# A change to a kernel

A Trainium2 kernel in Tile. Each change is traced through the code before it is run; then its result is given, and at the end why.

## The inputs

From the reference program:

~~~python
kernel_name = 'mk_gnn_resnorm_d1_gnn_r8_99b27d'
_drawn_inputs = setup_inputs
def setup_inputs(seed: int=0):
    np.random.seed(seed)
    _w = jnp.asarray
    def _rec_inputs():
        import jax
        import jax.numpy as jnp
        _gk = jax.random.key(seed)
        x = -0.0003713 + 1 * jax.random.normal(jax.random.fold_in(_gk, 1), (6250, 128), jnp.float32)
        _s = jax.random.randint(jax.random.fold_in(_gk, 2), (100000,), 0, 6250, jnp.int32)
        _d = jax.random.randint(jax.random.fold_in(_gk, 3), (100000,), 0, 6250, jnp.int32)
        _loop = jnp.arange(6250, dtype=jnp.int32)
        src = jnp.concatenate([_s, _d, _loop])
        dst = jnp.concatenate([_d, _s, _loop])
        _o = jnp.argsort(dst, stable=True)
        src = src[_o]
        dst = dst[_o]
        edge_attr_128 = 5.93493e-05 + 1.00006 * jax.random.normal(jax.random.fold_in(_gk, 11), (206250, 128), jnp.float32)
        return (x, src, dst, edge_attr_128)
    x, src, dst, edge_attr_128 = _rec_inputs()
    def _L0_gnn_setup():
        import jax, jax.numpy as jnp
        import numpy as np
        N_NODES = 12500
        N_EDGES = 75000
        HIDDEN = 128
        key = jax.random.key(seed)
        ks = jax.random.split(key, 12)
        s = 0.05
        x = jax.random.normal(ks[0], (N_NODES, HIDDEN), dtype=jnp.float32)
        edge_index = jax.random.randint(ks[1], (2, N_EDGES), 0, N_NODES, dtype=jnp.int64)
        edge_features = jax.random.normal(ks[2], (N_EDGES, HIDDEN), dtype=jnp.float32)
        global_feat = jax.random.normal(ks[3], (1, HIDDEN), dtype=jnp.float32)
        W_c = jax.random.normal(ks[4], (3 * HIDDEN, HIDDEN), dtype=jnp.float32) * s
        b_c = jnp.zeros((HIDDEN,), dtype=jnp.float32)
        W1 = jax.random.normal(ks[5], (HIDDEN, HIDDEN), dtype=jnp.float32) * s
        b1 = jnp.zeros((HIDDEN,), dtype=jnp.float32)
        W2 = jax.random.normal(ks[6], (HIDDEN, HIDDEN), dtype=jnp.float32) * s
        b2 = jnp.zeros((HIDDEN,), dtype=jnp.float32)
        W3 = jax.random.normal(ks[7], (HIDDEN, HIDDEN), dtype=jnp.float32) * s
        b3 = jnp.zeros((HIDDEN,), dtype=jnp.float32)
        return {'x': x, 'edge_index': edge_index, 'edge_features': edge_features, 'global_feat': global_feat, 'W_c': W_c, 'b_c': b_c, 'W1': W1, 'b1': b1, 'W2': W2, 'b2': b2, 'W3': W3, 'b3': b3}
    _L0_gnn_all = _L0_gnn_setup()
    _L0_gnn_in = {k: v for k, v in _L0_gnn_all.items() if k in ('global_feat', 'W_c', 'b_c', 'W1', 'b1', 'W2', 'b2', 'W3', 'b3')}
    del _L0_gnn_all
    return {'x': x, 'src': src, 'dst': dst, 'edge_attr_128': edge_attr_128, 'L0_gnn_global_feat': _L0_gnn_in['global_feat'], 'L0_gnn_W_c': _L0_gnn_in['W_c'], 'L0_gnn_b_c': _L0_gnn_in['b_c'], 'L0_gnn_W1': _L0_gnn_in['W1'], 'L0_gnn_b1': _L0_gnn_in['b1'], 'L0_gnn_W2': _L0_gnn_in['W2'], 'L0_gnn_b2': _L0_gnn_in['b2'], 'L0_gnn_W3': _L0_gnn_in['W3'], 'L0_gnn_b3': _L0_gnn_in['b3']}
def setup_inputs(seed=0):
    import zlib
    import numpy as np
    out = dict(_drawn_inputs(seed))
    spreads = {'L0_gnn_b_c': (0.0, 0.8),
     'L0_gnn_b1': (0.0, 0.8),
     'L0_gnn_b2': (0.0, 0.303),
     'L0_gnn_b3': (0.0, 0.1)}
    factors = {}
    for name, (base, spread) in spreads.items():
        noise = np.random.default_rng([zlib.crc32(name.encode()), seed]).standard_normal(out[name].shape)
        drawn = base * np.exp(spread * noise) if base else spread * noise
        out[name] = jnp.asarray(drawn.astype(out[name].dtype))
    for name, factor in factors.items():
        out[name] = (out[name] * factor).astype(out[name].dtype)
    return out
~~~

## The kernel

This version passes the check below. Parts that the changes do not touch are left out, as marked.

~~~python
from contextlib import ExitStack
import concourse.bass as bass
import concourse.tile as tile
from concourse import mybir
from concourse._compat import with_exitstack
F32 = mybir.dt.float32
BF16 = mybir.dt.bfloat16
I32 = mybir.dt.int32
I16 = mybir.dt.int16
U8 = mybir.dt.uint8
AF = mybir.ActivationFunctionType
ALU = mybir.AluOpType
DVE = mybir.EngineType.DVE
PSUM = bass.MemoryType.PSUM
P = 128
# ... lines 16 to 22 stand in the diff
QUAD = 4
PAIRS = LOAD_COLS // 2
THREE = 3
# ... lines 26 to 29 left out
CHUNK_ROWS = 1024
PLACES = 2
FILL = 4
# ... lines 33 to 43 stand in the diff
def kernel_body(
    ctx: ExitStack,
    tc: tile.TileContext,
# ... lines 47 to 59 left out
):
    nc = tc.nc
    N, D = x.shape
    E = edge_attr.shape[0]
    assert D == P and E >= P
    NB = N // BL + 1
    TB = sum(g[0] for g in GROUPS)
    NC = 2 * TB
    KB = QUAD * (NB + 1)
# ... lines 69 to 73 left out
    W = D + 1
    groups = []
    s0 = c0 = 0
    for n, (pairs, size, sub) in enumerate(GROUPS):
        c1 = TC if n == len(GROUPS) - 1 else min(TC, c0 + size)
        s1 = s0 + pairs
        rows = (c1 - c0) * P + (s1 - s0) * 2 * P
        nsc = (rows + NB * (sub * P - 1)) // (sub * P)
        groups.append((c0, c1, sub, nsc, s0, s1))
        c0, s0 = c1, s1
# ... lines 84 to 87 left out
    C_MAX = max(max(g[1] - g[0], 2 * (g[5] - g[4])) for g in groups)
    B_MAX = max(g[5] - g[4] for g in groups)
    Q_MAX = 2 * B_MAX // QUAD
    assert Q_MAX <= 128
    const = ctx.enter_context(tc.tile_pool(name="const", bufs=1))
    dram = ctx.enter_context(tc.tile_pool(name="dram", bufs=1, space=bass.MemoryType.DRAM))
# ... lines 94 to 118 left out
    z_x = dram.tile([P, N], F32, name="z_x")
    fold = const.tile([P, 2, D], F32, name="fold")
    z_bias = const.tile([P, 1], F32, name="z_bias")
# ... lines 122 to 129 left out
    def put_dma(engine, out, in_):
        ins = engine.dma_start(out, in_).ins
        if put["last"] is not None:
            tc.add_manual_dep(ins, put["last"].name, NO_SYNC, reason="one order of all transfers")
        put["last"] = ins
    def rows_dma(out, in_):
        for _ in range(2):
# ... lines 137 to 139 left out
    def sync_dma(out, in_):
        put_dma(nc.sync, out, in_)
    def node_rows_of(pool, n0, n, bufs=2):
        t = pool.tile([P, 4, D], F32, name="x_sb", bufs=bufs)
        if n // P:
            sync_dma(t[:, :n // P, :],
                             x[n0:n0 + n // P * P, :].rearrange("(b p) d -> p b d", p=P))
        if n % P:
            sync_dma(t[:n % P, n // P, :], x[n0 + n // P * P:n0 + n, :])
        return t
    with ExitStack() as phase:
        keep = phase.enter_context(tc.tile_pool(name="keep", bufs=1))
# ... lines 152 to 160 stand in the diff
        iota_ps = ps.tile([P, BL], F32, name="iota_ps")
        nc.vector.tensor_copy(iota_ps, iota_f[:, :BL])
        src_i = keep.tile([P, TC], I32, name="src_i")
# ... lines 164 to 167 left out
        pair_i = keep.tile([PN, NC], I32, name="pair_i")
# ... lines 169 to 174 left out
        same_h = keep.tile([KB, KB], BF16, name="same_h")
        earlier_h = keep.tile([KB, KB], BF16, name="earlier_h")
        minus = keep.tile([KB, KB], F32, name="minus")
# ... lines 178 to 183 left out
        def scratch(name):
            return per.tile([P, STEP * (NB + 1)], F32, name=name, bufs=1)
# ... lines 186 to 195 left out
        def node_codes(g):
            c0, c1, _, _, s0, s1 = groups[g]
            if c1 > c0:
                part, node, wrap = whole_nodes(src_i[:, c0:c1], c1 - c0)
# ... lines 200 to 211 left out
            if s1 > s0:
                a, b = 2 * s0, 2 * s1
                part, node, wrap = whole_nodes(pair_i[:, a:b], b - a)
# ... lines 215 to 221 left out
        def fill_rows(g):
            if g >= G:
                return []
            place = place_of[g]
            r0, r1 = filled_to[place], max(filled_to[place], rows_of[g])
            filled_to[place] = r1
            def one(r):
                k = min(FILL, (r1 - r) // P)
                sync_dma(
                    places[place][r:r + P * k, :].rearrange("(p k) c -> p (k c)", p=P),
                    fill[:, :k * W])
            return [lambda r=r: one(r) for r in range(r0, r1, P * FILL)]
        offs_of, pos_of, slot_of, pair_of = {}, {}, {}, {}
        def positions(g):
            c0, c1, sub, nsc, s0, s1 = groups[g]
            sc = sub * P
            steps = []
# ... lines 239 to 251 stand in the diff
                a, b = parts[k]
                n = b - a
                flat = hots_p.tile([P, NB * PART_COLS], BF16, name="ib")[:, :NB * n]
                ib = flat.rearrange("p (b g) -> p b g", b=NB)
                in_block[k] = flat, ib
# ... lines 257 to 267 stand in the diff
            def count_set(t):
                ib = pairs_in.tile([PN, STEP, NB + 1], BF16, name="pair_ib")
                in_set[t] = ib
                cols = slice(2 * s0 + t, 2 * s0 + t + STEP)
                nc.vector.tensor_tensor(
                    ib, pair_block[:, cols].unsqueeze(2).to_broadcast([PN, STEP, NB + 1]),
                    iota_ps[:PN, :NB + 1].unsqueeze(1).to_broadcast([PN, STEP, NB + 1]),
                    op=ALU.is_equal)
                small = whole(ps.tile([P, 4, P], F32, name="small", bufs=2))
                small_of[t] = small
                for q in range(per_set):
                    nc.tensor.matmul(
                        small[:KB, 500 + q:501 + q],
                        ib[:, q * QUAD:(q + 1) * QUAD].rearrange("p t b -> p (t b)"),
                        ones_h[:PN, :1], start=True, stop=True)
            def even_set(t):
                q0 = t // QUAD
                even_i = per.tile([KB, per_set], I32, name="even_i")
                small = small_of[t]
# ... lines 287 to 303 stand in the diff
                for q in range(per_set):
                    nc.tensor.matmul(
                        pr[:, q * QUAD * NB:(q + 1) * QUAD * NB], ones_h[:KB, :PN],
                        spread[:, q].rearrange("k (t b) -> k t b", b=NB + 1)[:, :, :NB],
                        start=False, stop=(q == per_set - 1))
            def slot_set(t):
                nc.vector.tensor_reduce(
                    slot_of[g][:PN, t:t + STEP],
                    small_of.pop(t)[:PN, :STEP * NB].rearrange("p (t b) -> p t b", b=NB),
                    axis=mybir.AxisListType.X, op=ALU.max)
# ... lines 314 to 330 stand in the diff
                                 start=True, stop=True)
            def all_sets3():
                got["all"] = per.tile([P, NB], F32, name="all")
                nc.vector.tensor_copy(got["all"], small_of.pop("all")[:, 256:256 + NB])
            def goals():
                small = whole(ps.tile([P, 4, P], F32, name="small", bufs=2))
                small_of["goals"] = small
                goal = per.tile([1, QUAD, NB + 1], F32, name="goal")
                nc.vector.tensor_copy(goal[:, :, :NB],
                                      got["next"][:1].unsqueeze(1).to_broadcast([1, QUAD, NB]))
                nc.vector.memset(goal[:, :, NB:], FAR)
                nc.tensor.matmul(small[:KB, :1], goal.rearrange("p t b -> p (t b)"),
                                 ones[:1, :1], start=True, stop=True)
            def goals2():
                small = small_of["goals"]
# ... lines 346 to 354 stand in the diff
                half_i = per.tile([KB, 3, Q_MAX], I32, name="half_i", bufs=1)
                jump = per.tile([KB, Q_MAX, 2, QUAD], BF16, name="jump")
                nc.vector.tensor_scalar(half_i[:, 0, :quads], by, 0.5, None, op0=ALU.mult)
                nc.vector.tensor_scalar(half_i[:, 1, :quads], half_i[:, 0, :quads], 8, None,
                                        op0=ALU.arith_shift_right)
                nc.vector.tensor_scalar(half_i[:, 2, :quads], half_i[:, 0, :quads], 255, None,
                                        op0=ALU.bitwise_and)
                for h in range(2):
                    nc.vector.tensor_tensor(
                        jump[:, :quads, h],
                        quad_of[:, h].unsqueeze(1).to_broadcast([KB, quads, QUAD]),
                        half_i[:, 1 + h, :quads].unsqueeze(2).to_broadcast([KB, quads, QUAD]),
                        op=ALU.mult)
                got["jump"] = jump
            def pair_set(t):
                q0 = t // QUAD
# ... lines 371 to 377 stand in the diff
                for q in range(per_set):
                    for h in range(2):
                        nc.tensor.matmul(small[:, q * QUAD:(q + 1) * QUAD], past[:, q],
                                         got["jump"][:, q0 + q, h], start=(h == 0), stop=(h == 1))
            def pair_set2(t):
                at = small_of.pop(("pair", t))[:, :STEP].rearrange("p (b two) -> p b two", two=2)
                for n in range(2):
                    rows = slice(64 * n, 64 * n + 64)
                    nc.vector.tensor_scalar(pair_of[g][rows, t // 2:(t + STEP) // 2],
                                            at[rows, :, n], half_p[rows], None, op0=ALU.add)
            def count2(k):
                if k == 0:
                    small = ps.tile([P, 4, P], F32, name="small", bufs=2)
                    got["sum"] = by_col(small.rearrange("p a b -> p (a b)"))
                n = parts[k][1] - parts[k][0]
                for j0 in range(0, n, POS_COLS):
                    j1 = min(n, j0 + POS_COLS)
# ... lines 395 to 397 left out
            def totals():
# ... lines 399 to 406 left out
                begin = per.tile([2, NB], BF16, name="begin")
# ... lines 408 to 412 left out
                    nc.vector.tensor_add(size_f, size_f, got["all"])
# ... lines 414 to 457 left out
            def place(k, j0, j1):
                m = j1 - j0
                pr = by_col(ps.tile([P, 4, P], F32, name="small", bufs=2)
                            .rearrange("p a b -> p (a b)"))[:, :, :m]
# ... lines 462 to 466 left out
                nc.tensor.matmul(pr, scale_h,
                                 got["begin"].unsqueeze(2).to_broadcast([2, NB, m]),
                                 start=False, stop=True)
                got[k, j0] = pr
            def place2(k, j0, j1):
                a = parts[k][0]
                m = j1 - j0
                at = by_col(scratch("first")[:, :512])[:, :, :m]
# ... lines 475 to 481 stand in the diff
                end_t = per.tile([NB, 1], F32, name="end_t")
                nc.tensor.transpose(small[:NB, 0, :], got["end"], ident)
                nc.vector.tensor_copy(end_t, small[:NB, 0, :1])
                ended = per.tile([NB, NSC_MAX], F32, name="ended")
                nc.vector.tensor_scalar(ended[:, :nsc], chunk_i[:, :nsc], end_t, None,
                                        op0=ALU.is_ge)
                offs = per.tile([1, NSC_MAX], I32, name="offs", bufs=4)
                offs_of[g] = offs
                flat = ps.tile([P, 4, P], F32, name="small", bufs=2).rearrange("p a b -> p (a b)")
                nc.tensor.matmul(flat[:1, :nsc], ones[:NB, :1], ended[:, :nsc],
                                 start=True, stop=True)
# ... lines 493 to 509 stand in the diff
                    steps.append(all_sets3)
                if k:
                    steps.append(lambda k=k: count2(k - 1))
            if parts:
                steps.append(lambda: count2(len(parts) - 1))
            elif sets:
                steps.append(all_sets3)
            steps.append(totals)
            todo = []
# ... lines 519 to 526 left out
            if parts and todo:
                steps.append(lambda: scan(0))
                steps += todo
                todo = []
# ... lines 531 to 533 left out
            todo = []
            for k, (a, b) in enumerate(parts):
                for j0 in range(0, b - a, POS_COLS):
                    j1 = min(b - a, j0 + POS_COLS)
                    if j1 == b - a and k + 1 < len(parts):
                        steps.append(lambda k=k: scan(k + 1))
                    steps.append(lambda k=k, j0=j0, j1=j1: place(k, j0, j1))
                    todo.append(lambda k=k, j0=j0, j1=j1: place2(k, j0, j1))
                    if len(todo) > 1:
                        steps.append(todo.pop(0))
            steps += todo
            steps.append(chunk_map)
            return steps
        def reduce_steps(g):
            _, _, sub, nsc, _, _ = groups[g]
# ... lines 549 to 555 stand in the diff
                chunks[i] = t
                sync_dma(
# ... lines 558 to 570 stand in the diff
                                             bias=chunks[i][:, lo + j, D:W], scale=-1.0)
                    nc.scalar.activation(hot[:, :m], hot[:, :m], AF.Relu, bias=ones[:, :1],
                                         scale=-1.0)
                    return
                nc.vector.scalar_tensor_tensor(
                    hot[:, :m], chunks[i][:, lo:lo + m, D:W].to_broadcast([P, m, BL]),
                    code_of(g), iota_ps.unsqueeze(1).to_broadcast([P, m, BL]),
# ... lines 578 to 625 stand in the diff
                    add()
            steps.append(end)
            return steps
        def node_rows():
            steps = []
            def flat():
                return ps.tile([P, 4, P], F32, name="small", bufs=2)
            def combine():
                turn = per.tile([P, 2, D], F32, name="turn", bufs=1)
# ... lines 635 to 647 left out
            def biases():
                small = flat()
                nc.tensor.matmul(small[:, 0, :1], w_sb["w1"], c_bias, start=True, stop=True)
                nc.vector.tensor_add(z_bias, small[:, 0, :1], cols[:, 1:2])
                nc.vector.tensor_scalar(neg_b2, cols[:, 2:3], -1.0, None, op0=ALU.mult)
                b2_all = per.tile([P, P], F32, name="b2_all", bufs=1)
                nc.vector.tensor_scalar(b2_all, ones, cols[:, 2:3], None, op0=ALU.mult)
                small = flat()
# ... lines 656 to 685 stand in the diff
            plain = [(g, "row", c, min(LOAD_COLS, min(b, T) - c), P)
                     for c in range(a, min(b, T), LOAD_COLS)]
            if R and b == TC:
                plain.append((g, "row", T, 1, R))
            pairs = [(g, "pair", t, min(PAIRS, s1 - t), P) for t in range(s0, s1, PAIRS)]
            mixed = sorted([((k + 0.5) / len(l), l[0][1], l[k]) for l in (plain, pairs) if l
                            for k in range(len(l))])
            pieces += [m[2] for m in mixed]
        rows_at, sets_at = {}, {}
        def load_rows(i):
            if i >= len(pieces):
                return
            g, kind, c, k, r = pieces[i]
            if kind == "pair":
                two = rows_p.tile([P, LOAD_COLS, W], F32, name="rows")
                rows_dma(two[:PN, :2 * k, :D],
                         edge_attr[:E0, :].rearrange("(p t) d -> p t d",
                                                     p=PN)[:, 2 * c:2 * (c + k), :])
                rows_at[i] = two
                return
            rows = rows_p.tile([P, LOAD_COLS, W], F32, name="rows")
            rows_at[i] = rows
            if r == P:
                rows_dma(
                    rows[:, :k, :D],
                    edge_attr[E0:E0 + P * T, :].rearrange("(p t) d -> p t d",
                                                          p=P)[:, c:c + k, :])
            else:
                rows_dma(rows[:r, 0, :D], edge_attr[E0 + P * T:, :])
        def late(i):
            return pieces[i][0] > G - len(TAIL) and pieces[i][1] == "row"
        def code_rows(i, ahead):
            if i >= len(pieces) or late(i) == ahead:
                return
            g, kind, c, k, r = pieces[i]
            if kind == "pair":
                nc.scalar.copy(rows_at[i][:PN, :2 * k, D:W],
                               pair_low[:, 2 * c:2 * (c + k)].unsqueeze(2))
                return
            copy = nc.scalar.copy if ahead else nc.gpsimd.tensor_copy
            copy(rows_at[i][:r, :k, D:W], low[:r, c:c + k].unsqueeze(2))
        def units(i):
            if i >= len(pieces) or pieces[i][1] != "pair":
                return []
            k = pieces[i][3]
            return [(i, lo, min(THREE, k - lo), n) for lo in range(0, k, THREE) for n in range(2)]
        hot_of, sorted_of = {}, {}
        def compare(unit):
            i, lo, m, n = unit
            g, _, c, _, _ = pieces[i]
            slot = slot_of[g]
            hot = sort_p.tile([P, THREE, P], F32, name="sort_hot")
            hot_of[unit] = hot
            for j in range(m):
                at = 2 * (c - groups[g][4] + lo + j) + n
                nc.scalar.activation(hot[:PN, j], by_slot[:PN], AF.Abs,
                                     bias=slot[:PN, at:at + 1], scale=-1.0)
            nc.scalar.activation(hot[:PN, :m], hot[:PN, :m], AF.Relu, bias=ones[:PN, :1],
                                 scale=-1.0)
        def gather(unit):
            i, lo, m, n = unit
            hot = hot_of.pop(unit)
            out = ps.tile([P, THREE, W], F32, name="sorted", bufs=2)
            sorted_of[unit] = out
            for j in range(m):
                nc.tensor.matmul(out[:, j, :], hot[:PN, j],
                                 rows_at[i][:PN, 2 * (lo + j) + n, :], start=True, stop=True)
        def settle(unit):
            i, lo, m, n = unit
            if i not in sets_at:
                sets_at[i] = sets_p.tile([P, PAIRS, 2, W], F32, name="pairs")
            out = sorted_of.pop(unit)
# ... lines 758 to 776 stand in the diff
                rows_at.pop(i)
                rows = sets_at.pop(i)
                dst = places[place_of[g]][:rows_of[g], :].rearrange("(n two) c -> n (two c)", two=2)
                last = rows_of[g] // 2 - 1
            else:
                rows = rows_at.pop(i)
                dst = places[place_of[g]][:rows_of[g], :]
            for j in range(k):
                if kind == "pair":
                    at = pair_of[g][:, c - groups[g][4] + j:c - groups[g][4] + j + 1]
                    s = nc.gpsimd.indirect_dma_start(
                        out=dst, out_offset=bass.IndirectOffsetOnAxis(ap=at, axis=0),
                        in_=rows[:, j].rearrange("p a b -> p (a b)"), in_offset=None,
                        bounds_check=last, oob_is_err=False)
                else:
                    at = pos_of[g][:r, c - groups[g][0] + j:c - groups[g][0] + j + 1]
                    s = nc.gpsimd.indirect_dma_start(
                        out=dst, out_offset=bass.IndirectOffsetOnAxis(ap=at, axis=0),
                        in_=rows[:r, j, :], in_offset=None)
                tc.declare_no_dep(s.ins, group="scatter",
                                  reason="no two edges of a group have one position")
                tc.add_to_no_dep_group("scatter", s.ins)
        def tables():
# ... lines 800 to 802 left out
            part = part_f[:KB]
            at = per.tile([KB, 6], F32, name="at_k", bufs=1)
# ... lines 805 to 842 left out
        with tc.manual_schedule(engines={ET.PE, ET.DVE, ET.Activation, ET.SP}):
# ... lines 844 to 851 left out
            put["todo"] = fill_rows(0)
            sync_dma(src_i[:, c1:T], by_part[:, c1:])
            sync_dma(pair_i, src[:E0].rearrange("(p t) -> p t", p=PN))
            if R:
                sync_dma(src_i[:R, T:TC], src[E0 + P * T:].rearrange("(p o) -> p o", o=1))
# ... lines 857 to 869 stand in the diff
            sync_dma(wc_sb, w_c.rearrange("(k p) d -> p k d", p=P))
            for name, w in (("w1", w1), ("w2", w2), ("w3", w3)):
                sync_dma(w_sb[name], w)
# ... lines 873 to 915 stand in the diff
    ps = ctx.enter_context(tc.tile_pool(name="ps_mlp", bufs=1, space=PSUM))
    tiles = [(n0, min(4 * P, N - n0)) for n0 in range(0, N, 4 * P)]
    order = tiles[-1:] + tiles[:-1]
    parts = [order[:4]] + [order[i:i + 3] for i in range(4, len(order), 3)]
    h1, h2, sub_z, x_of = {}, {}, {}, {}
    def blocks(w):
        return [(lo, hi, r) for lo, hi, r in ((0, w // P, P), (w // P, -(-w // P), w % P))
                if lo < hi]
    def z_of(layer, n0, w):
        z = ps.tile([P, 4 * P], F32, name="z_ps", bufs=6)
# ... lines 926 to 952 left out
    def last_layer(now, n0, w):
        mv, stats, at = now["mv"], now["stats"], now["at"]
        y_ps = ps.tile([P, 4, D], F32, name="y_ps", bufs=2)
        h = h2.pop(n0)
        for q0 in range(0, w, P):
# ... lines 958 to 961 left out
        for lo, hi, r in blocks(w):
# ... lines 963 to 972 left out
    def norm(now, last):
# ... lines 974 to 981 left out
        for _ in range(3):
# ... lines 983 to 985 left out
        if last:
            minus = work.tile([P, 16], F32, name="minus")[:, :nb]
            nc.vector.scalar_tensor_tensor(minus, mv[:, :nb, 0], -1.0, g,
                                           op0=ALU.mult, op1=ALU.mult)
        for n0, w, y, at in now["done"]:
# ... lines 991 to 1005 left out
    for n0, w in order:
        zx_of[n0] = work.tile([P, 4 * P], F32, name="zx_sb", bufs=len(tiles))
        sync_dma(zx_of[n0][:, :w], z_x[:, n0:n0 + w])
    for n0, w in order:
        x_of[n0] = node_rows_of(work, n0, w, bufs=len(tiles))
        for lo, hi, r in blocks(w):
# ... lines 1012 to 1014 left out
    with tc.manual_schedule(engines={ET.PE, ET.DVE, ET.Activation, ET.SP}):
        part_of = {t: k for k, part in enumerate(parts) for t in part}
        now = None
        z_of(1, *order[0])
        for step in range(len(order) + 2):
            first, second, third = (order[k] if 0 <= k < len(order) else None
# ... lines 1021 to 1040 left out
def kernel(**inputs):
# ... lines 1042 to 1046 left out
    for name in _INS:
        a = np.ascontiguousarray(inputs[name])
        arrays[f"in_{name}"] = a
        args.append(nc.dram_tensor(f"in_{name}", a.shape, mybir.dt.from_np(a.dtype),
                                   kind="ExternalInput").ap())
    args.append(nc.dram_tensor("out_0", inputs["x"].shape, F32, kind="ExternalOutput").ap())
# ... lines 1053 to 1056 left out
~~~

## The check

Each version is built for the chip and then run in the instruction-level simulator with its race detector on. The run must end, and the outputs must be finite and agree with the reference within bounds. A version can fail by a data race, a semaphore race, a deadlock, NaN or inf, wrong values, a read of memory that it has not written, or a refusal by the build. The simulator fills memory that was never written with NaN and refuses most reads of bytes that still belong to an earlier tile. Tile gives a tile its slot at its first write; tiles of one tag take their slots in the order in which the code first writes them, while other ready work may be reordered; a deadlock over slots is found when the kernel is built.

## Change 1, to the kernel above

~~~diff
--- before.py
+++ after.py
@@ -16,7 +16,7 @@
 BL = 2 * P
 EPS = 1e-5
 GROUPS = ((0, 60, 2), (70, 50, 2), (90, 50, 2), (130, 60, 2), (140, 90, 2), (170, 80, 2),
-          (0, 160, 2), (0, 70, 2))
+          (0, 150, 2), (0, 70, 1), (0, 27, 1))
 LOAD_COLS = 6
 PN = 104
 STEP = 20
@@ -33,11 +33,12 @@
 HALF = 4
 POS_COLS = 20
 PART_COLS = 60
-AHEAD = (0.75, 0.95, None, 0.75)
+SCATTER = 1.25
+LOADED, CODED, COMPARED, GATHERED, SETTLED = 34.0, 21.0, 17.5, 14.0, 10.5
+PREP, SUM, FILLED = 0.85, 0.97, 0.75
+NODES = (2, 6)
 SUMS = 3
-LEAD = 8
-CODED = 5
-COMPARED = 4
+ROWS = 12
 TABLES = 6
 NO_SYNC = mybir.DependencyInfo(mybir.DependencyClass.NoSync, mybir.DependencyReason.SCHED_ONLY)
 @with_exitstack
@@ -152,9 +153,9 @@
         per = phase.enter_context(tc.tile_pool(name="per", bufs=2))
         hots_p = phase.enter_context(tc.tile_pool(name="in_block", bufs=3))
         pairs_in = phase.enter_context(tc.tile_pool(name="pairs_in", bufs=2))
-        rows_p = phase.enter_context(tc.tile_pool(name="rows", bufs=LEAD + 2))
-        sets_p = phase.enter_context(tc.tile_pool(name="sets", bufs=5))
-        chunks_p = phase.enter_context(tc.tile_pool(name="chunks", bufs=4))
+        rows_p = phase.enter_context(tc.tile_pool(name="rows", bufs=ROWS))
+        sets_p = phase.enter_context(tc.tile_pool(name="sets", bufs=6))
+        chunks_p = phase.enter_context(tc.tile_pool(name="chunks", bufs=5))
         sort_p = phase.enter_context(tc.tile_pool(name="sort", bufs=5))
         hots = phase.enter_context(tc.tile_pool(name="hots", bufs=4))
         ps = phase.enter_context(tc.tile_pool(name="ps", bufs=1, space=PSUM))
@@ -239,13 +240,8 @@
             sets = range(0, 2 * (s1 - s0), STEP)
             quads = 2 * (s1 - s0) // QUAD
             per_set = STEP // QUAD
-            if sets:
-                slot_of[g] = per.tile([P, 2 * B_MAX], F32, name="slot", bufs=2)
-                pair_of[g] = per.tile([P, B_MAX], I32, name="pair", bufs=2)
             parts = [(a, min(c1, a + PART_COLS)) for a in range(c0, c1, PART_COLS)]
             in_block, so_far, got = {}, {}, {}
-            pos = per.tile([P, C_MAX], I32, name="pos", bufs=3)
-            pos_of[g] = pos
             def by_col(t):
                 return t[:, :NB * POS_COLS].rearrange("p (b g) -> p b g", b=NB)
             def count(k):
@@ -257,11 +253,17 @@
                 nc.vector.tensor_tensor(
                     ib, block[:, a:b].unsqueeze(1).to_broadcast([P, NB, n]),
                     iota_ps[:, :NB].unsqueeze(2).to_broadcast([P, NB, n]), op=ALU.is_equal)
-            evens = starts = earlier = None
-            if sets:
-                evens = per.tile([KB, Q_MAX], BF16, name="evens", bufs=2)
-                starts = per.tile([KB, Q_MAX], F32, name="starts", bufs=2)
-                earlier = per.tile([KB, Q_MAX], F32, name="earlier", bufs=1)
+            own = {}
+            def opened():
+                if parts:
+                    pos_of[g] = per.tile([P, C_MAX], I32, name="pos", bufs=3)
+                if sets:
+                    slot_of[g] = per.tile([P, 2 * B_MAX], F32, name="slot", bufs=2)
+                    pair_of[g] = per.tile([P, B_MAX], I32, name="pair", bufs=2)
+                    own["evens"] = per.tile([KB, Q_MAX], BF16, name="evens", bufs=2)
+                    own["starts"] = per.tile([KB, Q_MAX], F32, name="starts", bufs=2)
+                    own["earlier"] = per.tile([KB, Q_MAX], F32, name="earlier", bufs=1)
+            steps.append(opened)
             in_set, small_of = {}, {}
             def whole(t):
                 return t.rearrange("p a b -> p (a b)")
@@ -287,17 +289,17 @@
                 nc.vector.tensor_scalar(even_i, small[:KB, 500:500 + per_set], 1.0, None,
                                         op0=ALU.add)
                 nc.vector.tensor_scalar(even_i, even_i, 510, None, op0=ALU.bitwise_and)
-                nc.vector.tensor_copy(evens[:, q0:q0 + per_set], even_i)
+                nc.vector.tensor_copy(own["evens"][:, q0:q0 + per_set], even_i)
                 nc.tensor.matmul(small[:KB, 506:506 + per_set], lower_h,
-                                 evens[:, q0:q0 + per_set], start=True, stop=True)
+                                 own["evens"][:, q0:q0 + per_set], start=True, stop=True)
             def rank_set(t):
                 q0 = t // QUAD
                 small = small_of[t]
-                nc.vector.tensor_copy(starts[:, q0:q0 + per_set], small[:KB, 506:506 + per_set])
+                nc.vector.tensor_copy(own["starts"][:, q0:q0 + per_set], small[:KB, 506:506 + per_set])
                 spread = pairs_in.tile([KB, per_set, P], BF16, name="spread")[:, :, :KB]
                 nc.vector.tensor_tensor(
                     spread, unit_h.unsqueeze(1).to_broadcast([KB, per_set, KB]),
-                    starts[:, q0:q0 + per_set].unsqueeze(2).to_broadcast([KB, per_set, KB]),
+                    own["starts"][:, q0:q0 + per_set].unsqueeze(2).to_broadcast([KB, per_set, KB]),
                     op=ALU.mult)
                 pr = small[:PN, :STEP * NB]
                 nc.tensor.matmul(pr, rank_h, in_set.pop(t)[:, :, :NB], start=True, stop=False)
@@ -314,17 +316,17 @@
             def all_sets():
                 small = whole(ps.tile([P, 4, P], F32, name="small", bufs=2))
                 small_of["all"] = small
-                nc.tensor.matmul(small[:KB, :quads], same_h, evens[:, :quads],
+                nc.tensor.matmul(small[:KB, :quads], same_h, own["evens"][:, :quads],
                                  start=True, stop=True)
-                nc.tensor.matmul(small[:KB, 128:128 + quads], earlier_h, evens[:, :quads],
+                nc.tensor.matmul(small[:KB, 128:128 + quads], earlier_h, own["evens"][:, :quads],
                                  start=True, stop=True)
             def all_sets2():
                 small = small_of["all"]
                 total = per.tile([KB, Q_MAX], F32, name="total", bufs=1)
                 nc.vector.tensor_tensor_scan(total[:, :quads], ones[:KB, :quads],
                                              small[:KB, :quads], 0.0, op0=ALU.mult, op1=ALU.add)
-                nc.vector.tensor_sub(earlier[:, :quads], total[:, :quads], small[:KB, :quads])
-                nc.vector.tensor_add(earlier[:, :quads], earlier[:, :quads],
+                nc.vector.tensor_sub(own["earlier"][:, :quads], total[:, :quads], small[:KB, :quads])
+                nc.vector.tensor_add(own["earlier"][:, :quads], own["earlier"][:, :quads],
                                      small[:KB, 128:128 + quads])
                 nc.tensor.matmul(small[:, 256:256 + NB],
                                  total[:, quads - 1:quads].to_broadcast([KB, P]), first_of,
@@ -346,9 +348,9 @@
                 base = per.tile([KB, 1], F32, name="base")
                 nc.vector.tensor_copy(base, small[:KB, :1])
                 nc.vector.scalar_tensor_tensor(
-                    earlier[:, :quads], earlier[:, :quads], base, starts[:, :quads],
+                    own["earlier"][:, :quads], own["earlier"][:, :quads], base, own["starts"][:, :quads],
                     op0=ALU.add, op1=ALU.subtract)
-                nc.tensor.matmul(small[:KB, 128:128 + quads], minus, earlier[:, :quads],
+                nc.tensor.matmul(small[:KB, 128:128 + quads], minus, own["earlier"][:, :quads],
                                  start=True, stop=True)
             def goals3():
                 by = small_of.pop("goals")[:KB, 128:128 + quads]
@@ -371,7 +373,7 @@
                 past = pairs_in.tile([KB, per_set, P], BF16, name="spread")
                 nc.vector.tensor_tensor(
                     past, twice[:KB].unsqueeze(1).to_broadcast([KB, per_set, P]),
-                    starts[:, q0:q0 + per_set].unsqueeze(2).to_broadcast([KB, per_set, P]),
+                    own["starts"][:, q0:q0 + per_set].unsqueeze(2).to_broadcast([KB, per_set, P]),
                     op=ALU.is_ge)
                 small = whole(ps.tile([P, 4, P], F32, name="small", bufs=2))
                 small_of["pair", t] = small
@@ -475,7 +477,7 @@
                 nc.vector.tensor_mul(at, got.pop((k, j0)), in_block[k][1][:, :, j0:j1])
                 with nc.allow_low_precision("whole numbers below 2^24"):
                     nc.vector.tensor_reduce(
-                        pos[:, a - c0 + j0:a - c0 + j1], at.rearrange("p b g -> p g b"),
+                        pos_of[g][:, a - c0 + j0:a - c0 + j1], at.rearrange("p b g -> p g b"),
                         axis=mybir.AxisListType.X, op=ALU.add)
             def chunk_map():
                 small = ps.tile([P, 4, P], F32, name="small", bufs=2)
@@ -493,17 +495,19 @@
                 nc.vector.tensor_scalar(offs[:, :nsc], flat[:1, :nsc], float(NB - 1), float(BL),
                                         op0=ALU.min, op1=ALU.mult)
             for t in sets:
+                steps.append(lambda t=t: count_set(t))
                 if t:
                     steps.append(lambda t=t: rank_set(t - STEP))
-                steps.append(lambda t=t: count_set(t))
+                steps.append(lambda t=t: even_set(t))
                 if t:
                     steps.append(lambda t=t: slot_set(t - STEP))
-                steps.append(lambda t=t: even_set(t))
             if sets:
+                steps.append(lambda: None)
                 steps.append(lambda: rank_set(sets[-1]))
                 steps.append(all_sets)
                 steps.append(lambda: slot_set(sets[-1]))
                 steps.append(all_sets2)
+                steps.append(lambda: None)
             for k in range(len(parts)):
                 steps.append(lambda k=k: count(k))
                 if k == 0 and sets:
@@ -549,7 +553,9 @@
             per_load = min(8, CHUNK_ROWS // (sub * P))
             src_rows = places[place_of[g]]
             loads = [(s, min(per_load, nsc - s)) for s in range(0, nsc, per_load)]
-            chunks, hot_of = {}, {}
+            halves = [(i, lo, min(HALF, k * sub - lo)) for i, (_, k) in enumerate(loads)
+                      for lo in range(0, k * sub, HALF)]
+            chunks, hots_of = {}, {}
             def load(i):
                 s, k = loads[i]
                 t = chunks_p.tile([P, CHUNK_ROWS // P, W], F32, name="chunks")
@@ -558,13 +564,12 @@
                     t[:, :k * sub].rearrange("p (s j) c -> p s (j c)", j=sub),
                     src_rows[s * sub * P:(s + k) * sub * P, :].rearrange(
                         "(s p j) c -> p s (j c)", p=P, j=sub))
-            def match(i, lo):
-                s, k = loads[i]
-                m = min(HALF, k * sub - lo)
+            def match(n):
+                i, lo, m = halves[n]
                 hot = hots.tile([P, HALF, BL], F32, name="hot")
-                hot_of[i, lo] = hot
+                hots_of[n] = hot
                 by, of = TAIL[g - G] if g >= G - len(TAIL) else (0, 1)
-                if i % of < by:
+                if n % of < by:
                     codes = iota_f[:, int(code_of(g)):int(code_of(g)) + BL]
                     for j in range(m):
                         nc.scalar.activation(hot[:, j], codes, AF.Abs,
@@ -578,48 +583,50 @@
                     op0=ALU.subtract, op1=ALU.is_equal)
             at_of = {}
             pending = []
-            def product(i, q):
-                k = loads[i][1]
-                t = chunks[i]
-                part = ps.tile([P, 2, BL], F32, name="part", bufs=SUMS)
-                for s in range(q, min(k, q + 2)):
-                    for j in range(sub):
-                        nc.tensor.matmul(part[:, s - q, :], t[:, s * sub + j, :D],
-                                         hot_of[i, (s * sub + j) // HALF * HALF][
-                                             :, (s * sub + j) % HALF],
-                                         start=(j == 0), stop=(j == sub - 1))
-                if q + 2 >= k:
+            def product(n):
+                i, lo, m = halves[n]
+                t, hot = chunks[i], hots_of.pop(n)
+                for q in range(lo // sub, (lo + m) // sub, 2):
+                    part = ps.tile([P, 2, BL], F32, name="part", bufs=SUMS)
+                    to = min((lo + m) // sub, q + 2)
+                    for s in range(q, to):
+                        for j in range(sub):
+                            nc.tensor.matmul(part[:, s - q, :], t[:, s * sub + j, :D],
+                                             hot[:, s * sub + j - lo],
+                                             start=(j == 0), stop=(j == sub - 1))
+                    pending.append((i, q, to, part))
+                    while len(pending) > SUMS - 1:
+                        add()
+                if n + 1 == len(halves) or halves[n + 1][0] != i:
                     del chunks[i]
-                    for lo in range(0, k * sub, HALF):
-                        del hot_of[i, lo]
-                pending.append((i, q, part))
             def add():
-                i, q, part = pending.pop(0)
+                i, q, to, part = pending.pop(0)
                 s0, k = loads[i]
                 if q == 0:
                     _, at_of[i] = nc.values_load_multi_w_load_instructions(
                         offs_of[g][:, s0:s0 + k], engines=[DVE], min_val=0,
                         max_val=(NB - 1) * BL,
                         skip_runtime_bounds_check_because="it is held under the last block")
-                for s in range(q, min(k, q + 2)):
+                for s in range(q, to):
                     here = sums_t[:, bass.ds(at_of[i][s], BL)]
                     nc.vector.tensor_add(here, here, part[:, s - q, :])
-                if q + 2 >= k:
+                if to == k:
                     del at_of[i]
             steps = []
-            n = len(loads)
-            for i in range(min(2, n)):
-                steps.append(lambda i=i: load(i))
-            for i in range(n):
-                def one(i=i):
-                    if i + 2 < n:
-                        load(i + 2)
-                    for lo in range(0, loads[i][1] * sub, HALF):
-                        match(i, lo)
-                    for q in range(0, loads[i][1], 2):
-                        product(i, q)
-                        while len(pending) > SUMS - 1:
-                            add()
+            ahead = 3
+            def begin():
+                for i in range(min(ahead, len(loads))):
+                    load(i)
+                match(0)
+            steps.append(begin)
+            for n in range(len(halves)):
+                def one(n=n):
+                    i, lo, _ = halves[n]
+                    if lo == 0 and i + ahead < len(loads):
+                        load(i + ahead)
+                    if n + 1 < len(halves):
+                        match(n + 1)
+                    product(n)
                 steps.append(one)
             def end():
                 while pending:
@@ -656,30 +663,53 @@
                 nc.tensor.matmul(small[:, 0, :], ones[:1, :], b3_row, start=True, stop=False)
                 nc.tensor.matmul(small[:, 0, :], b2_all, w_sb["w3"], start=False, stop=True)
                 nc.vector.tensor_copy(b3_all, small[:, 0, :])
-            x_ts = {}
+            of = {}
+            blocks_at = list(range(0, -(-N // P), 4))
+            def span(b0):
+                return b0 * P, min(N, (b0 + 4) * P)
+            def fetch(b0):
+                n0, n1 = span(b0)
+                of[b0] = node_rows_of(per, n0, n1 - n0)
             def turn(b0):
-                n0, n1 = b0 * P, min(N, (b0 + 4) * P)
-                x_sb = node_rows_of(per, n0, n1 - n0)
                 turned = flat()
-                for b in range(b0, -(-n1 // P)):
+                x_sb = of.pop(b0)
+                for b in range(b0, -(-span(b0)[1] // P)):
                     r = min(P, N - b * P)
                     nc.tensor.transpose(turned[:, b - b0, :r], x_sb[:r, b - b0, :], ident[:r, :r])
-                x_ts[b0] = per.tile([P, 4 * P], F32, name="x_t", bufs=1)
-                nc.vector.tensor_copy(x_ts[b0][:, :n1 - n0],
-                                      turned.rearrange("p b n -> p (b n)")[:, :n1 - n0])
+                of["turn", b0] = turned
+            def turn2(b0):
+                n0, n1 = span(b0)
+                x_t = per.tile([P, 4 * P], F32, name="x_t", bufs=1)
+                nc.vector.tensor_copy(x_t[:, :n1 - n0], of.pop(("turn", b0)).rearrange(
+                    "p b n -> p (b n)")[:, :n1 - n0])
+                of["x", b0] = x_t
             def first(b0):
-                n0, n1 = b0 * P, min(N, (b0 + 4) * P)
+                n0, n1 = span(b0)
                 z_ps = flat().rearrange("p b n -> p (b n)")
-                nc.tensor.matmul(z_ps[:, :n1 - n0], fold[:, 0, :], x_ts.pop(b0)[:, :n1 - n0],
+                nc.tensor.matmul(z_ps[:, :n1 - n0], fold[:, 0, :], of.pop(("x", b0))[:, :n1 - n0],
                                  start=True, stop=True)
+                of["z", b0] = z_ps
+            def first2(b0):
+                n0, n1 = span(b0)
                 z_sb = per.tile([P, 4 * P], F32, name="z_sb", bufs=1)
-                nc.vector.tensor_scalar(z_sb[:, :n1 - n0], z_ps[:, :n1 - n0], z_bias, None,
-                                        op0=ALU.add)
-                sync_dma(z_x[:, n0:n1], z_sb[:, :n1 - n0])
-            steps += [combine, biases]
-            for b0 in range(0, -(-N // P), 4):
-                steps.append(lambda b0=b0: turn(b0))
-                steps.append(lambda b0=b0: first(b0))
+                nc.vector.tensor_scalar(z_sb[:, :n1 - n0], of.pop(("z", b0))[:, :n1 - n0], z_bias,
+                                        None, op0=ALU.add)
+                of["out", b0] = z_sb
+            def store(b0):
+                n0, n1 = span(b0)
+                sync_dma(z_x[:, n0:n1], of.pop(("out", b0))[:, :n1 - n0])
+            steps += [combine, lambda: fetch(0), biases]
+            for k, b0 in enumerate(blocks_at):
+                def one(k=k, b0=b0):
+                    if k:
+                        store(blocks_at[k - 1])
+                    if k + 1 < len(blocks_at):
+                        fetch(blocks_at[k + 1])
+                    turn(b0)
+                steps.append(one)
+                for step in (turn2, first, first2):
+                    steps.append(lambda step=step, b0=b0: step(b0))
+            steps.append(lambda: store(blocks_at[-1]))
             return steps
         pieces = []
         for g, (a, b, _, _, s0, s1) in enumerate(groups):
@@ -758,19 +788,6 @@
             for h in range(2):
                 nc.scalar.copy(sets_at[i][64 * n:64 * n + 64, lo:lo + m, h, :],
                                out[64 * h:64 * h + 64, :m, :])
-        def sort_steps(i):
-            first, second, third = (units(i + COMPARED - k) for k in range(3))
-            steps = []
-            for u in range(max(len(first), len(second), len(third))):
-                def one(u=u):
-                    if u < len(third):
-                        settle(third[u])
-                    if u < len(second):
-                        gather(second[u])
-                    if u < len(first):
-                        compare(first[u])
-                steps.append(one)
-            return steps
         def scatter_rows(i):
             g, kind, c, k, r = pieces[i]
             if kind == "pair":
@@ -857,13 +874,20 @@
             nc.gpsimd.iota(chunk_i, pattern=[[1, NSC_MAX]], base=0, channel_multiplier=0,
                            allow_small_or_imprecise_dtypes=True)
             nc.gpsimd.memset(sums_t, 0.0)
-            for i in range(LEAD):
-                load_rows(i)
+            begins = []
+            now = 0.0
+            for _, _, _, k, _ in pieces:
+                begins.append(now)
+                now += SCATTER * k
+            for i, t in enumerate(begins):
+                if t < LOADED:
+                    load_rows(i)
             while put["todo"]:
                 put["todo"].pop(0)()
             node_codes(0)
-            for i in range(CODED):
-                code_rows(i, True)
+            for i, t in enumerate(begins):
+                if t < CODED:
+                    code_rows(i, True)
             for step in positions(0):
                 step()
             tables()
@@ -873,43 +897,49 @@
             for i, v in enumerate((b_c, b1, b2, global_feat.rearrange("o d -> (o d)"))):
                 sync_dma(cols[:, i:i + 1], v.rearrange("(p o) -> p o", o=1))
             sync_dma(b3_row, b3.rearrange("(o d) -> o d", o=1))
-            i = 0
             assert G > 6
-            nodes = []
+            events = []
+            def when(t, step):
+                events.append((t, len(events), step))
+            def over(steps, t0, t1):
+                for k, step in enumerate(steps):
+                    when(t0 + (k + 0.5) / len(steps) * (t1 - t0), step)
+            for i, t in enumerate(begins):
+                if t >= LOADED:
+                    when(t - LOADED, lambda i=i: load_rows(i))
+                if t >= CODED:
+                    when(t - CODED, lambda i=i: code_rows(i, True))
+                mine = units(i)
+                for u, unit in enumerate(mine):
+                    late_by = SCATTER * pieces[i][3] * u / len(mine)
+                    when(t - COMPARED + late_by, lambda unit=unit: compare(unit))
+                    when(t - GATHERED + late_by, lambda unit=unit: gather(unit))
+                    when(t - SETTLED + late_by, lambda unit=unit: settle(unit))
+                when(t, lambda i=i: (code_rows(i, False), scatter_rows(i)))
+            nodes, held = node_rows(), 0
             for g in range(G):
                 mine = [q for q in range(len(pieces)) if pieces[q][0] == g]
+                t0 = begins[mine[0]]
+                t1 = begins[mine[-1]] + SCATTER * pieces[mine[-1]][3]
                 prep = []
                 for k in range(g + 1 + (g > SOONER), min(G, g + 2 + (g >= SOONER))):
                     prep += [lambda k=k: node_codes(k)] + positions(k)
-                sums = reduce_steps(g - 1) if g else []
-                if g == 3:
-                    nodes = node_rows()
-                other = nodes[:-(-len(nodes) // (6 - g))] if 3 <= g < 6 else []
-                if 3 <= g < 6:
-                    nodes = nodes[len(other):]
-                filled = fill_rows(g + 1)
-                done = [0, 0, 0, 0]
-                for q in mine:
-                    load_rows(i + LEAD)
-                    code_rows(i + CODED, True)
-                    code_rows(i, False)
-                    scatter_rows(i)
-                    now = [sort_steps(i)]
-                    i += 1
-                    for w, todo in enumerate((prep, sums, other, filled)):
-                        share = (q - mine[0] + 1) / len(mine)
-                        if w == 2:
-                            share = (share - 0.8) / 0.15
-                        else:
-                            share = share / AHEAD[w]
-                        share = max(0.0, min(1.0, share))
-                        upto = int(round(len(todo) * share))
-                        now.append(todo[done[w]:upto])
-                        done[w] = upto
-                    for _, _, step in sorted(
-                            (((k + 0.5) / len(part), w, step) for w, part in enumerate(now)
-                             for k, step in enumerate(part)), key=lambda t: t[:2]):
-                        step()
+                if NODES[0] <= g < NODES[1]:
+                    upto = len(nodes)
+                    if g + 1 < NODES[1]:
+                        upto = 3 + (upto - 3) * (g + 1 - NODES[0]) // (NODES[1] - NODES[0]) // 4 * 4
+                    part = nodes[held:upto]
+                    held = upto
+                    middle = t0 + PREP * (t1 - t0)
+                    over(part, middle, t1)
+                    over(prep, t0, middle)
+                else:
+                    over(prep, t0, t0 + PREP * (t1 - t0))
+                if g:
+                    over(reduce_steps(g - 1), t0, t0 + SUM * (t1 - t0))
+                over(fill_rows(g + 1), t0, t0 + FILLED * (t1 - t0))
+            for _, _, step in sorted(events, key=lambda e: e[:2]):
+                step()
             for step in reduce_steps(G - 1):
                 step()
     work = ctx.enter_context(tc.tile_pool(name="work", bufs=1))
~~~

### Trace

1. Hunks in order.
 - `GROUPS`: 8 to 9 entries, the last two with sub 1.
 - Constants: lead counts become times.
 - Pools: `rows` 10 to 12, `sets` 5 to 6, `chunks` 4 to 5.
 - `positions`: tile() calls move into `opened`; `evens`, `starts`, `earlier` and `pos` go through `own` or `pos_of`; the set steps are reordered (tags `small`, `pair_ib`).
 - `reduce_steps`: works by halves (tags `chunks`, `hot`, `part`).
 - `node_rows`: split into fetch, turn, turn2, first, first2, store (`x_sb`, `x_t`, `z_sb`, `small`).
 - `sort_steps`: removed. An event list sorted by time now drives everything.

2. Group sizes. TB = 70+90+130+140+170 = 600, so 104 rows of 1200 edges are 124800. The remaining 81450 edges give T = 636, R = 42, and TC should be 637. The first eight column counts sum to 610, so the last group takes 610 to 637, matching its 27. NB = 25. Group 7: nsc = (8960+25·127)//128 = 94. Group 8: (3456+3175)//128 = 51. Group 5, with 234, stays the largest. C_MAX stays 340 and Q_MAX 85. `iota_f`'s width, `code_of`, `TAIL` and `SOONER` are left out, so nothing is concluded from them.

3. Are names used before they exist? All `positions(k)` calls after `positions(0)` now happen while the event list is built. The body only makes lists and closures; `steps.append(opened)` precedes the set steps, so `own[...]` and `pos_of[g]` are filled when that event runs. `pos` appears only for groups with `parts`, and only "row" pieces read it. The lambdas bind `i`, `k`, `t`, `step`, `b0` and `unit` by default arguments.

4. Set order with two `small` slots. Count(0), even(0), count(20), rank(0), even(20), slot(0), count(40): by count(40), slot(0) has read the first tile for the last time. `pair_ib`, two slots: rank(0) reads tile 0 before count(40) writes. At the end, `all_sets` holds one slot and the last set the other, and `slot_set` frees it. Columns: 20·25 = 500, counts 500..504, evens 506..510, within 512. Start flags clear bits, not data, as the Trainium skill's PSUM page says, so finished counts survive the later start in that bank.

5. Could node steps take `small` slots amid preparation? `over(prep, t0, middle)` and `over(part, middle, t1)` do not overlap. Blocks: 49 node blocks make 13 fours, 3+52+1 = 56 steps. Splits: 3+13//4·4 = 15, 3+24 = 27, 3+36 = 39, then 56. Each cut falls after a `first2`, with no `small` tile open. `x_sb`: fetch(k+1) follows turn(k-1), two live. `z_sb`: store(k-1) opens step k, ahead of first2(k). The last block has 106 rows, and `store(blocks_at[-1])` closes it.

6. `product`. sub 2: a half of 4 holds two chunks and one `part`. sub 1: per_load = 8, halves at lo 0 and 4, parts at q = lo and lo+2. `pending` is cut to 2 after each append, so the third of three `part` slots is free for the next one. Last load of group 7: 94 = 11·8+6, halves 4 and 2; the last `to` equals 6 = k and `del at_of[i]` runs. Group 8: 51 = 6·8+3, half m = 3, q = 0 and 2, `to` = 2 then 3. A bank holds 2·256 fp32 = 2 KiB. `hot` has two live of 4; `chunks` has i to i+3, four of 5. Sub 1 loads eight DVE values where four were loaded before; the builder's register limit is not shown.

7. Rows. A load at t-34 is released by its scatter at t, or for a pair by its last gather near t-12. Row pieces last 7.5, pair pieces 3.75; a window of 34 holds at most about 10 full pieces, plus one or two short ones, and the pairs leave sooner. Twelve slots hold them. `sets` lives 10.5, about four pieces, of six.

8. `sorted` has two PSUM slots, but settle follows gather by 3.5. Steady units are 1.875 apart: the third gather falls at 3.75, after settle at 3.5. At the end of group 1 the last pair piece has k = 1: gathers at 6.25, 6.875, 7.5 and 9.375 come before the first settle at 9.75. So the third gather is written before the release of the slot it needs. Is that a cycle?

9. PE blocks at 7.5, but settle is on ACT. ACT work ahead of 9.75 must not need PE work from 7.5 on. The last compare there is at 9.625 (gather 13.125), unit 5 counted from the first at 6.25. `sort_hot` has 5 slots, so it needs unit 0's gather, which is done. A cycle would need a compare at least seven units later ahead of that settle, seven units within time 7.

10. The densest place is the end of group 3: gathers 0, 1.875, 3.75, 4.375, 5, 6.875, 8.75, 10.625, then a row piece. Settle of unit 2 is at 7.25; the last compare before it is unit 7 at 7.125, needing gather 2, not the blocked gather 4. Groups 4 and 5 end in k = 2, which is less dense. The code copies on ACT use loads issued 13 earlier and `pair_low` from the first preparation step. This is a stall, not a cycle.

11. Are slots and codes ready in time? Group 0 lasts 75; group 1's first compare is at 57.5. The set steps are roughly the first half of `positions(1)`, done near 32 to 40 of 63.75. `pair_of` is done by 63.75, before the scatter at 75. Group 1 lasts about 150: preparation ends at 127.5 and the first compare is at 132.5.

12. DRAM places. Loads of group g-1 are issued after all its scatters (earlier times) and before group g+1's scatters (sum share 0.97). Fills end at 0.75 of the preceding group. `sync_dma` and the scatters use Tile-tracked tiles; the no-dependency group covers only scatters, whose positions are distinct within one group g; between the scatters of groups g-1 and g+1 into one place, the tracked loads of group g-1 keep the order.

13. Space. Rows +2·3096, sets +3096, chunks +4128 make 13416 bytes per partition. Known large parts now: rows 37152, sets 18576, chunks 20640, sums about 25600, hots 16384, in_block 9000, sort 7680. That is about 135 KB of the roughly 208 KiB that the skill's SBUF page gives; the many smaller tiles are partly hidden, so the total cannot be formed.

14. Weighing. No certain fault was found. The riskiest new access is the third `sorted` gather written before its slot's settle; the five `sort_hot` slots and ACT's independence close it. Remaining doubts are hidden: SBUF total, DVE registers, tail codes with nine groups. The forecast is a pass; a build refusal for space would be the likeliest failure.

Verdict before the run: it passes the check (chance of passing: 73 in 100).

### Result

The version passed the check. It also gave the right result on a Trainium2 chip.

## Why change 1 passed

A near version deadlocked:

~~~text
DeadlockException: Deadlock detected!
Tile small_5912 (needed by I-5913, InstMatmult from kernel.py::281) is waiting for a slot of tag 'small' (without tag= or offset=, a tile's tag is its name) of pool 'ps' (bufs=2); all of that tag's slots are held by small_5751, small_5841.
Tile chunks_6132 (needed by I-6133, InstDMACopy from kernel.py::132) is waiting for a slot of tag 'chunks' (without tag= or offset=, a tile's tag is its name) of pool 'chunks' (bufs=5); all of that tag's slots are held by chunks_5805, chunks_5807, chunks_5851, chunks_5953, chunks_6048.
If the tiles on a line above must be live at the same time, raise bufs= for their tag or give some of them another tag.
[cut]
~~~

From that version to this one:

~~~diff
--- before.py
+++ after.py
@@ -926,5 +926,7 @@
                     prep += [lambda k=k: node_codes(k)] + positions(k)
                 if NODES[0] <= g < NODES[1]:
-                    upto = len(nodes) * (g + 1 - NODES[0]) // (NODES[1] - NODES[0])
+                    upto = len(nodes)
+                    if g + 1 < NODES[1]:
+                        upto = 3 + (upto - 3) * (g + 1 - NODES[0]) // (NODES[1] - NODES[0]) // 4 * 4
                     part = nodes[held:upto]
                     held = upto
~~~

The change could most easily have broken on tag `small`, which has two slots. A pair group's preparation needs both: `count_set(20)` writes a second tile before `slot_set(0)` has read the first. No node step may therefore leave a `small` tile open when the next group's preparation starts.

`nodes` has 3 + 13·4 + 1 = 56 steps. The line `upto = 3 + (upto - 3) * (g + 1 - NODES[0]) // (NODES[1] - NODES[0]) // 4 * 4` cuts at 15, 27 and 39, each just after a `first2`, so nothing is open.

The near version's `len(nodes) * ...` cuts at 14, 28 and 42. Cuts 14 and 42 come after `first`, with `z_ps` unread, and cut 28 comes after `turn`, with `turned` unread. That tile stays held until node steps resume behind the preparation.

The message shows a matmul waiting for `small` while `small_5751` and `small_5841` hold both slots. Likely one is the node tile and the other a set's tile, and likely the cut is 14; neither is named. The five held `chunks` tiles are likely a consequence, since their products queue behind the stuck matmul.

The slot counts and order come from the code, and the exhausted tag comes from the message.

The trace in hindsight. The forecast was right. Step 5 decided it: it counted 56 steps, found the cuts 15, 27 and 39, and noted that "Each cut falls after a `first2`", which is exactly what the near version lacks. Step 4 supplies the other half, two `small` slots in use by the sets.

Recounted: 637 columns, 94 and 51 chunks, the gather times of steps 8 to 10, 13416 and about 135 KB all hold. 

Steps 2, 6, 11 and 13 leaned on left-out lines (`iota_f`, registers, `SOONER`, small tiles). The pass settles the doubts over SBUF space, DVE registers and tail codes for this version. Step 14 put `sorted` first; the near run shows the node cut was at least as tight.

To carry over. When a list of steps is split over time windows beside other work that needs every slot of a shared tag, compute each cut and check that no tile of that tag is written before the cut and last read after it.
